# A change to a kernel

A Trainium2 kernel in Tile for eight cores. Each change is traced through the code before it is run; then its result is given, and at the end why.

## The inputs

From the reference program:

~~~python
kernel_name = 'mk_cond_seq_d2_seqx_r4_c72371'
~~~

The reference program's inputs, by name, type and shape, before any split over the cores:

~~~text
x: bfloat16 [8, 256, 256]
cond_2048: bfloat16 [8, 512]
mask_BxSx1_fk1: bfloat16 [8, 256, 1]
L0_cond_ln_g: bfloat16 [256]
L0_cond_ln_b: bfloat16 [256]
L0_cond_ada_w: bfloat16 [768, 512]
L0_cond_ada_b: bfloat16 [768]
L0_cond_in_proj_w: bfloat16 [1024, 256]
L0_cond_conv_w: bfloat16 [512, 4]
L0_cond_conv_b: bfloat16 [512]
L0_cond_x_proj_w: bfloat16 [96, 512]
L0_cond_dt_proj_w: bfloat16 [512, 64]
L0_cond_dt_proj_b: bfloat16 [512]
L0_cond_A_log: bfloat16 [512, 16]
L0_cond_D_param: bfloat16 [512]
L0_cond_out_proj_w: bfloat16 [256, 512]
L1_cond_ln_w: bfloat16 [256]
L1_cond_ln_b: bfloat16 [256]
L1_cond_Wq: bfloat16 [256, 256]
L1_cond_bq: bfloat16 [256]
L1_cond_Wk: bfloat16 [256, 256]
L1_cond_bk: bfloat16 [256]
L1_cond_Wv: bfloat16 [256, 256]
L1_cond_bv: bfloat16 [256]
L1_cond_W_emb: bfloat16 [512, 512]
L1_cond_b_emb: bfloat16 [512]
L1_cond_ln2_w: bfloat16 [256]
L1_cond_ln2_b: bfloat16 [256]
L1_cond_W_out: bfloat16 [256, 256]
L1_cond_b_out: bfloat16 [256]
~~~

## The kernel

This version passes the check below. Lines that stand in the diff are not repeated here, as marked.

~~~python
import numpy as np
import concourse.bass as bass
import concourse.tile as tile
from concourse import mybir
F32 = mybir.dt.float32
BF = mybir.dt.bfloat16
AF = mybir.ActivationFunctionType
OP = mybir.AluOpType
AX = mybir.AxisListType
PS = bass.MemoryType.PSUM
ET = mybir.EngineType
ALL = ("core_a", "core_b", "hbm")
def input_shard_spec():
    return {
        "x": (ALL, None, None),
        "cond_2048": (ALL, None),
        "mask_BxSx1_fk1": (ALL, None, None),
    }
def kernel(tc, ins, outs):
    nc = tc.nc
    out = outs[0]
    with (
        tc.tile_pool(name="const", bufs=1) as cp,
        tc.tile_pool(name="wk", bufs=2) as wk,
        tc.tile_pool(name="dram", bufs=1, space=bass.MemoryType.DRAM) as dp,
    ):
        with tc.manual_schedule(engines={ET.PE, ET.Activation, ET.DVE, ET.Pool, ET.SP}):
            mine = body(tc, ins, cp, wk, dp)
        every = cp.tile([128, 8, 512], BF, name="every")
        with tc.collective(replica_groups=[list(range(8))], shared_outs=[every[:]], sems=1) as cc:
            (recv,) = cc.sems
            inc = cc.remote_dma_broadcast_einops(every[:], mine[:], remote_sem=recv, repeat="R p f -> S p R f")
            cc.wait_inc(recv, inc, acquire=[every[:]])
        nc.sync.dma_start(out=out.rearrange("b (c p) d -> p b c d", p=128), in_=every[:].rearrange("p b (c d) -> p b c d", c=2))
def body(tc, ins, cp, wk, dp):
    nc = tc.nc
    pe, act, dve, pool, sp = nc.tensor, nc.scalar, nc.vector, nc.gpsimd, nc.sync
    x = ins["x"]
    cond = ins["cond_2048"]
    mask = ins["mask_BxSx1_fk1"]
    L0 = {k[len("L0_cond_"):]: v for k, v in ins.items() if k.startswith("L0_cond_")}
    L1 = {k[len("L1_cond_"):]: v for k, v in ins.items() if k.startswith("L1_cond_")}
    blk_np = np.kron(np.eye(4, dtype=np.float32), np.ones((32, 32), np.float32))
    hd_np = np.kron(np.eye(4, dtype=np.float32), np.ones((32, 1), np.float32))
    aff_np = np.zeros((128, 4), np.float32)
    aff_np[0] = (0.0, 1.0, 0, 0)
    aff_np[1] = (-1.0, 999424.0, 0, 0)
    aff_np[2] = (-1.0, 576.0, 0, 0)
    const_d = nc.inline_tensor(np.concatenate([blk_np, hd_np, aff_np], axis=1))
    act.preload_act_table_set("silu_and_others")
    warm = cp.tile([128, 512], BF, name="warm")
    dve.memset(warm[:], 0.0)
    ones_f = cp.tile([128, 128], BF, name="ones_f")
    dve.memset(ones_f[:], 1.0)
    ident = cp.tile([128, 128], BF, name="ident")
    pool.affine_select(out=ident[:], in_=ones_f[:], pattern=[[-1, 128]], base=0, channel_multiplier=1, compare_op=OP.is_equal, fill=0.0)
    x_sb = cp.tile([128, 2, 256], BF, name="x_sb")
    xr = x[0].rearrange("(c p) d -> p c d", p=128)
    sp.dma_start(out=x_sb[:], in_=xr)
    cbc = cp.tile([128, 512], BF, name="cbc")
    act.dma_start(out=cbc[:], in_=cond[0].partition_broadcast(128))
# ... lines 62 to 68 stand in the diff
    win = cp.tile([128, 8, 256], BF, name="win")
    winr = L0["in_proj_w"].rearrange("(k p) d -> p k d", p=128)
# ... lines 71 to 80 stand in the diff
    xpw = cp.tile([96, 512], BF, name="xpw")
    sp.dma_start(out=xpw[:], in_=L0["x_proj_w"][:, :])
    dpw = cp.tile([128, 4, 64], BF, name="dpw")
    sp.dma_start(out=dpw[:], in_=L0["dt_proj_w"].rearrange("(k p) r -> p k r", p=128))
    def row(src, n, name, eng=sp):
        t = cp.tile([1, n], BF, name=name)
        eng.dma_start(out=t[:], in_=src.rearrange("(o n) -> o n", o=1))
        return t
    dpb = row(L0["dt_proj_b"], 512, "dpb")
    alog = cp.tile([128, 4, 16], BF, name="alog")
    sp.dma_start(out=alog[:], in_=L0["A_log"].rearrange("(k p) n -> p k n", p=128))
    sp.dma_start(out=ada_w[:, 4:6, :], in_=adr[:, 4:6, :])
    dprm_b = cp.tile([128, 4], BF, name="dprm_b")
    sp.dma_start(out=dprm_b[:], in_=L0["D_param"].rearrange("(k p) -> p k", p=128))
    wout = cp.tile([128, 2, 512], BF, name="wout")
    sp.dma_start(out=wout[:], in_=L0["out_proj_w"].rearrange("(k p) d -> p k d", p=128))
    wemb = cp.tile([128, 4, 512], BF, name="wemb")
    neghalf = cp.tile([128, 2], F32, name="neghalf")
    pool.memset(neghalf[:], -0.5)
    a_t = [cp.tile([128, 16, 256], F32, name=f"a{i}") for i in range(2)]
    for t in a_t:
        dve.memset(t[:, :, 0:1], 0.0)
    xin = cp.tile([128, 4, 259], BF, name="xin")
    dve.memset(xin[:, :, 0:3], 0.0)
    va = cp.tile([128, 2, 2, 129], BF, name="va")
    dve.memset(va[:, :, :, 128:129], 1.0)
    ones_r = cp.tile([1, 256], BF, name="ones_r")
    dve.memset(ones_r[:], 1.0)
    kq3 = cp.tile([3, 256], BF, name="kq3")
    kb3 = cp.tile([3, 256], BF, name="kb3")
    dve.memset(kq3[:], 1.0)
    dve.memset(kb3[:], 1.0)
    eps = cp.tile([128, 1], F32, name="eps")
    pool.memset(eps[:], 1e-5)
    pro = tc.tile_pool(name="pro", bufs=7, space=PS)
    pp = pro.__enter__()
    prw = tc.tile_pool(name="prw", bufs=1, space=PS)
    pw = prw.__enter__()
    wps = pw.tile([128, 512], F32, name="wps")
    def warmup(n, t=None, w=512):
        for _ in range(n):
            pe.matmul((wps if t is None else t)[:, 0:w], lhsT=warm[:, 0:128], rhs=warm[:, 0:w], start=True, stop=True)
    warmup(9)
    sc = cp.tile([128, 512], BF, name="sc")
    act.activation(out=sc[:], in_=cbc[:], func=AF.Silu)
    ada = cp.tile([128, 6], F32, name="ada")
    junk = cp.tile([128, 512], BF, name="junk")
    junk2 = cp.tile([128, 512], BF, name="junk2")
    def ada_mm(k):
        dve.scalar_tensor_tensor(out=junk[:], in0=ada_w[:, k, :], scalar=1.0, in1=sc[:], op0=OP.mult, op1=OP.mult, accum_out=ada[:, k : k + 1])
    def ln_stats(src, mv, c):
        st = wk.tile([128, 6], F32, tag="bnst", name="bnst")
        dve.bn_stats(out=st[:], in_=src)
        dve.bn_aggr(out=mv[:, c, :], in_=st[:])
    mv0 = cp.tile([128, 2, 2], F32, name="mv0")
    rs0 = cp.tile([128, 2], F32, name="rs0")
    for c in range(2):
        ln_stats(x_sb[:, c, :], mv0, c)
    pool.tensor_scalar(out=rs0[:], in0=mv0[:, :, 1], scalar1=1e-5, scalar2=1.0, op0=OP.add, op1=OP.mult)
    pool.tensor_tensor(out=rs0[:], in0=rs0[:], in1=neghalf[:], op=OP.pow)
    junk3 = [cp.tile([128, 512], BF, name=f"junk3{i}") for i in range(3)]
    pool.tensor_tensor(out=junk3[0][:], in0=ada_w[:, 1, :], in1=sc[:], op=OP.mult)
    cdiag = cp.tile([128, 16, 128], BF, name="cdiag")
    cwf = conv_w[:].rearrange("p k c -> p (k c)")
    for g in range(2):
        pool.affine_select(out=cdiag[:, g * 8 : g * 8 + 8, :], in_=cwf[:, g * 8 : g * 8 + 8].rearrange("p (n o) -> p n o", o=1).broadcast_to([128, 8, 128]), pattern=[[0, 8], [-1, 128]], base=0, channel_multiplier=1, compare_op=OP.is_equal, fill=0.0)
    for i, k in enumerate((4, 5)):
        pool.tensor_tensor(out=junk3[1 + i][:], in0=ada_w[:, k, :], in1=sc[:], op=OP.mult)
    ddiag = cp.tile([128, 4, 128], BF, name="ddiag")
# ... lines 150 to 164 stand in the diff
    dve.tensor_add(adf[:], ada[:, 2:4], ada_b[:, 2:4])
    dve.scalar_tensor_tensor(out=s1[:], in0=adf[:], scalar=1.0, in1=ln_g, op0=OP.add, op1=OP.mult)
# ... lines 167 to 174 stand in the diff
            pe.transpose(xnT_ps[:, dk, c * 128 : (c + 1) * 128], xn[:, c, dk * 128 : (dk + 1) * 128], ident[:])
    winT = cp.tile([128, 2, 1024], BF, name="winT")
    tpx = pp.tile([128, 2, 512], BF, tag="p", name="tpx")
    for dk in range(2):
        for e in range(4):
            pe.transpose(tpx[:, dk, e * 128 : (e + 1) * 128], win[:, e, dk * 128 : (dk + 1) * 128], ident[:])
    act.activation(out=winT[:, :, 0:512], in_=tpx[:], func=AF.Copy)
# ... lines 182 to 191 stand in the diff
        for i in range(2):
            e = g * 2 + i
            for dk in range(2):
                pe.matmul(p[:, i, :], lhsT=winT[:, dk, e * 128 : (e + 1) * 128], rhs=xnT[:, dk, :], start=(dk == 0), stop=(dk == 1))
# ... lines 196 to 211 stand in the diff
        p = pp.tile([128, 256], F32, tag="p", name="p_c")
        for j in range(4):
            pe.matmul(p[:], lhsT=cdiag[:, k * 4 + j, :], rhs=xin[:, k, j : j + 256], start=(j == 0), stop=(j == 3))
        act.activation(out=u[:, k, :], in_=p[:], func=AF.Silu, bias=conv_b[:, k : k + 1])
    def zproj(g):
        p = pp.tile([128, 2, 256], F32, tag="p", name="p_z")
        for i in range(2):
            e = g * 2 + i
# ... lines 220 to 229 stand in the diff
    for k in range(4):
        pe.matmul(p_xd[:], lhsT=xpT[:, k, :], rhs=u[:, k, :], start=(k == 0), stop=(k == 3))
    p_bt = pp.tile([128, 2, 16], F32, tag="p", name="p_bt")
# ... lines 233 to 239 stand in the diff
    xdbl = cp.tile([96, 256], BF, name="xdbl")
    dve.tensor_copy(xdbl[0:64, :], p_xd[0:64, :])
    bt = cp.tile([128, 2, 16], F32, name="bt")
    dve.tensor_copy(bt[:], p_bt[:])
    dve.tensor_copy(xdbl[64:96, :], p_xd[64:96, :])
    cdr = dp.tile([16, 256], BF, name="cdr")
    sp.dma_start(out=cdr[:], in_=xdbl[80:96, :])
    crep = cp.tile([128, 16, 256], BF, name="crep")
    for g in range(4):
        sp.dma_start(out=crep[:, g * 4 : g * 4 + 4, :], in_=cdr[g * 4 : g * 4 + 4, :].partition_broadcast(128))
    sp.dma_start(out=wemb[:], in_=L1["W_emb"].rearrange("(k p) d -> p k d", p=128))
    const_f = cp.tile([128, 136], F32, name="const_f")
    sp.dma_start(out=const_f[:], in_=const_d[:, :])
    prow(rowsB, L1["ln_w"], 0, 2, sp)
    prow(rowsB, L1["ln_b"], 2, 2, sp)
    prow(rowsB, L1["ln2_w"], 4, 2, sp)
    prow(rowsB, L1["ln2_b"], 6, 2, sp)
    prow(rowsB, mask[0].rearrange("t o -> (t o)"), 8, 2, sp)
    prow(rowsB, L1["b_emb"], 10, 4, sp)
    sp.dma_start(out=kb3[0:1, :], in_=L1["bk"].rearrange("(o n) -> o n", o=1))
    for r in range(1, 3):
        sp.dma_start(out=kq3[r : r + 1, :], in_=mask[0].rearrange("t o -> o t"))
    bq = row(L1["bq"], 256, "bq")
    bv = row(L1["bv"], 256, "bv")
    bo = row(L1["b_out"], 256, "bo")
    w1 = {}
    for nm in ("Wk", "Wq", "Wv", "W_out"):
# ... lines 267 to 282 stand in the diff
    bd = cp.tile([128, 2, 16, 128], BF, name="bd")
    pdt = {}
    def dt_mm(k):
        p = pg.tile([128, 256], F32, tag="g", name="p_dt")
        pe.matmul(p[:], lhsT=dpT[:, k * 128 : (k + 1) * 128], rhs=xdbl[0:64, :], start=True, stop=False)
# ... lines 288 to 296 stand in the diff
        act.activation(out=t1[:], in_=t1[:], func=AF.Exp, scale=-1.0)
        act.activation(out=t1[:], in_=t1[:], func=AF.Ln, bias=1.0)
    def dt_fin(k):
        dve.scalar_tensor_tensor(out=dt[:, k, :], in0=pdt[k][:], scalar=0.0, in1=tsp[k][:], op0=OP.max, op1=OP.add)
    def dtu_mul(k, eng):
        eng.tensor_tensor(out=dtu[:, k, :], in0=dt[:, k, :], in1=u[:, k, :], op=OP.mult)
    def dtu_T(k, evict):
        tp = pg.tile([128, 2, 128], BF, tag="g", name="tp_dtu")
        for c in range(2):
            pe.transpose(tp[:, c, :], dtu[:, k, c * 128 : (c + 1) * 128], ident[:])
        evict(dtuT[:, :, k * 128 : (k + 1) * 128], tp[:])
    def bd_piece(n0, n):
        for c in range(2):
            pool.affine_select(out=bd[:, c, n0 : n0 + n, :], in_=bt[:, c, n0 : n0 + n].rearrange("p (n o) -> p n o", o=1).broadcast_to([128, n, 128]), pattern=[[0, n], [-1, 128]], base=0, channel_multiplier=1, compare_op=OP.is_equal, fill=0.0)
    def exps(k, ns):
        for n in ns:
# ... lines 313 to 335 stand in the diff
    x1 = cp.tile([128, 2, 256], F32, name="x1")
    woT = cp.tile([128, 4, 256], BF, name="woT")
    wog = cp.tile([128, 2, 512], BF, name="wog")
    ypd = {}
    S = {}
    def b_mm(k, g):
        bp = pb.tile([128, 4, 256], F32, tag="b", name="bp")
        for r in range(0, 4, 2):
# ... lines 344 to 355 stand in the diff
        ns = slice(g * 4 + lo, g * 4 + lo + n)
        eng.tensor_tensor(out=hc_t[k % 2][:, ns, :], in0=h_t[k % 2][:, ns, :], in1=crep[:, ns, :], op=OP.mult)
    def y_start(k):
        yp = py.tile([128, 256], F32, tag="y", name="yp")
        pe.matmul(yp[:], lhsT=ddiag[:, k, :], rhs=u[:, k, :], start=True, stop=False)
        ypd[k] = yp
    def y_warm(k, n=2):
        for _ in range(n):
            pe.matmul(ypd[k][:], lhsT=warm[:, 0:128], rhs=warm[:, 0:256], start=False, stop=False)
    def y_acc(k, ns):
        for n in ns:
            pe.matmul(ypd[k][:], lhsT=ident[:], rhs=hc_t[k % 2][:, n, :], start=False, stop=(n == 15))
    def y_gate(k, c=None):
        ts = slice(0, 256) if c is None else slice(c * 128, c * 128 + 128)
        dve.tensor_tensor(out=yg[:, k, ts], in0=ypd[k][:, ts], in1=zs[:, k, ts], op=OP.mult)
    def out_mm(k, p):
# ... lines 372 to 378 stand in the diff
            i = k * 4 + g
            last = k == 3 and g == 3
            if last:
                scan(k, g, bps[i], 0, 2)
                cmul(k, g, dve, 0, 2)
                scan(k, g, bps[i], 2, 2)
# ... lines 385 to 395 stand in the diff
                pk_, pg_ = (i - 1) // 4, (i - 1) % 4
                if pg_ == 0:
# ... lines 398 to 430 stand in the diff
                            pe.matmul(p[:, e : e + 1], lhsT=wemb[:, kk, e * 128 : (e + 1) * 128], rhs=scol[:, kk : kk + 1], start=(kk == 0), stop=(kk == 3))
                    S["emb_p"] = p
# ... lines 433 to 438 stand in the diff
                emb = cp.tile([128, 4], F32, name="emb")
                s2 = cp.tile([128, 2], F32, name="s2")
                b2 = cp.tile([128, 2], F32, name="b2")
                dve.tensor_add(emb[:], S["emb_p"][:], colB[:, 10:14])
                dve.scalar_tensor_tensor(out=s2[:], in0=emb[:, 0:2], scalar=1.0, in1=colB[:, 4:6], op0=OP.add, op1=OP.mult)
                dve.scalar_tensor_tensor(out=b2[:], in0=emb[:, 0:2], scalar=1.0, in1=colB[:, 6:8], op0=OP.add, op1=OP.mult)
                dve.tensor_add(b2[:], b2[:], emb[:, 2:4])
                dve.tensor_scalar(out=kq3[:], in0=kq3[:], scalar1=const_f[0:3, 132:133], scalar2=const_f[0:3, 133:134], op0=OP.add, op1=OP.mult)
    p_x1 = []
    for c in range(2):
        p_x1.append(pg.tile([128, 256], F32, tag="g", name="p_x1"))
        for k in range(3):
            pe.matmul(p_x1[c][:], lhsT=yg[:, k, c * 128 : (c + 1) * 128], rhs=woT[:, k, :], start=(k == 0), stop=False)
    y_warm(3, 2)
    y_acc(3, range(12, 16))
    l1w, l1b, mcf = colB[:, 0:2], colB[:, 2:4], colB[:, 8:10]
    for c in range(2):
# ... lines 456 to 467 stand in the diff
    xn1T = cp.tile([128, 2, 256], BF, name="xn1T")
    warmup(8, wp2, 256)
    for c in range(2):
        dve.tensor_add(x1[:, c, :], p_x1[c][:], x_sb[:, c, :])
# ... lines 472 to 497 stand in the diff
        pe.matmul(pk2[c][:], lhsT=kq3[:, CS[c]], rhs=kb3[:], start=False, stop=False)
    nkm = cp.tile([128, 2], F32, name="nkm")
    kdiag = cp.tile([128, 2, 128], BF, name="kdiag")
# ... lines 501 to 548 stand in the diff
    rs2 = cp.tile([128, 2], F32, name="rs2")
    y2 = cp.tile([128, 2, 256], BF, name="y2")
    hT = cp.tile([128, 2, 256], BF, name="hT")
    mine = cp.tile([128, 512], BF, name="mine")
    pys = []
    for c in range(2):
        p = pg.tile([128, 2, 132], F32, tag="g", name="p_y")
        for j in range(2):
            pe.matmul(p[:, j, :], lhsT=qe[:, j, CS[c]], rhs=att[:, j, :], start=True, stop=True)
        pys.append(p)
    warmup(12, wp2, 256)
    for c in range(2):
        p = pys[c]
        dve.reciprocal(qrs[:, c, :].rearrange("p (j h) -> p j h", j=2), p[:, :, 128:132])
        for j in range(2):
            dve.tensor_tensor(out=yn[:, c, CS[j]].rearrange("p (h e) -> p h e", e=32), in0=p[:, j, 0:128].rearrange("p (h e) -> p h e", e=32), in1=qrs[:, c, j * 4 : j * 4 + 4].rearrange("p (h o) -> p h o", o=1).broadcast_to([128, 4, 32]), op=OP.mult)
# ... lines 565 to 583 stand in the diff
~~~

## The check

Each version is built for the chip and then run in the instruction-level simulator with its race detector on. The run must end, and the outputs must be finite and agree with the reference within bounds. A version can fail by a data race, a semaphore race, a deadlock, NaN or inf, wrong values, a read of memory that it has not written, or a refusal by the build. The simulator fills memory that was never written with NaN and refuses most reads of bytes that still belong to an earlier tile. Tile gives a tile its slot at its first write; tiles of one tag take their slots in the order in which the code first writes them, while other ready work may be reordered; a deadlock over slots is found when the kernel is built.

## Change 1, to the kernel above

~~~diff
--- before.py
+++ after.py
@@ -62,7 +62,8 @@
     ada_w = cp.tile([128, 6, 512], BF, name="ada_w")
     adr = L0["ada_w"].rearrange("(k p) c -> p k c", p=128)
     sp.dma_start(out=ada_w[:, 2:4, :], in_=adr[:, 2:4, :])
-    rowsA = cp.tile([18, 128], BF, name="rowsA")
+    rowsA = cp.tile([10, 128], BF, name="rowsA")
+    rowsC = cp.tile([8, 128], BF, name="rowsC")
     rowsB = cp.tile([18, 128], BF, name="rowsB")
     def prow(t, src, off, k, eng):
         eng.dma_start(out=t[off : off + k, :], in_=src.rearrange("(k p) -> k p", p=128))
@@ -71,10 +72,10 @@
     prow(rowsA, L0["ada_b"], 0, 6, act)
     sp.dma_start(out=ada_w[:, 0:2, :], in_=adr[:, 0:2, :])
     sp.dma_start(out=win[:, 0:4, :], in_=winr[:, 0:4, :])
-    prow(rowsA, L0["ln_g"], 6, 2, pool)
-    prow(rowsA, L0["ln_b"], 8, 2, pool)
-    prow(rowsA, L0["conv_b"], 10, 4, pool)
-    prow(rowsA, cond[0], 14, 4, pool)
+    prow(rowsA, L0["ln_g"], 6, 2, act)
+    prow(rowsA, L0["ln_b"], 8, 2, act)
+    prow(rowsC, L0["conv_b"], 0, 4, pool)
+    prow(rowsC, cond[0], 4, 4, pool)
     conv_w = cp.tile([128, 4, 4], BF, name="conv_w")
     sp.dma_start(out=conv_w[:], in_=L0["conv_w"].rearrange("(k p) c -> p k c", p=128))
     sp.dma_start(out=win[:, 4:8, :], in_=winr[:, 4:8, :])
@@ -150,15 +151,15 @@
     pool.affine_select(out=ddiag[:], in_=dprm_b[:].rearrange("p (n o) -> p n o", o=1).broadcast_to([128, 4, 128]), pattern=[[0, 4], [-1, 128]], base=0, channel_multiplier=1, compare_op=OP.is_equal, fill=0.0)
     ada_mm(2)
     ada_mm(3)
-    pk_ps = pp.tile([128, 18], BF, tag="p", name="pk_ps")
-    cols = cp.tile([128, 18], F32, name="cols")
-    pe.transpose(pk_ps[:], rowsA[:], ident[0:18, 0:18])
+    ada_mm(0)
+    xn = cp.tile([128, 2, 256], BF, name="xn")
+    for c in range(2):
+        dve.tensor_scalar(out=xn[:, c, :], in0=x_sb[:, c, :], scalar1=mv0[:, c, 0:1], scalar2=rs0[:, c : c + 1], op0=OP.subtract, op1=OP.mult)
+    pk_ps = pp.tile([128, 10], BF, tag="p", name="pk_ps")
+    cols = cp.tile([128, 10], F32, name="cols")
+    pe.transpose(pk_ps[:], rowsA[:], ident[0:10, 0:10])
     dve.tensor_copy(cols[:], pk_ps[:])
     ada_b, ln_g, ln_b = cols[:, 0:6], cols[:, 6:8], cols[:, 8:10]
-    conv_b, ccol = cols[:, 10:14], cols[:, 14:18]
-    xn = cp.tile([128, 2, 256], BF, name="xn")
-    for c in range(2):
-        dve.tensor_scalar(out=xn[:, c, :], in0=x_sb[:, c, :], scalar1=mv0[:, c, 0:1], scalar2=rs0[:, c : c + 1], op0=OP.subtract, op1=OP.mult)
     s1 = cp.tile([128, 2], F32, name="s1")
     b1 = cp.tile([128, 2], F32, name="b1")
     adf = cp.tile([128, 2], F32, name="adf")
@@ -167,8 +168,11 @@
     dve.scalar_tensor_tensor(out=b1[:], in0=adf[:], scalar=1.0, in1=ln_b, op0=OP.add, op1=OP.mult)
     dve.tensor_add(b1[:], b1[:], ada_b[:, 0:2])
     act.activation(out=junk3[0][:], in_=junk3[0][:], func=AF.Copy, accum_out=ada[:, 1:2])
-    ada_mm(0)
     dve.tensor_add(b1[:], b1[:], ada[:, 0:2])
+    pc_ps = pp.tile([128, 8], BF, tag="p", name="pc_ps")
+    colsC = cp.tile([128, 8], F32, name="colsC")
+    conv_b, ccol = colsC[:, 0:4], colsC[:, 4:8]
+    warmup(6)
     xnT_ps = pp.tile([128, 2, 256], BF, tag="p", name="xnT_ps")
     for dk in range(2):
         for c in range(2):
@@ -182,10 +186,14 @@
     xnT = cp.tile([128, 2, 256], BF, name="xnT")
     act.activation(out=xnT[:, 0, :], in_=xnT_ps[:, 0, :], func=AF.Identity, scale=s1[:, 0:1], bias=b1[:, 0:1])
     dve.tensor_scalar(out=xnT[:, 1, :], in0=xnT_ps[:, 1, :], scalar1=s1[:, 1:2], scalar2=b1[:, 1:2], op0=OP.mult, op1=OP.add)
+    pe.transpose(pc_ps[:], rowsC[:], ident[0:8, 0:8])
+    dve.tensor_copy(colsC[:], pc_ps[:])
     tpz = pp.tile([128, 2, 512], BF, tag="p", name="tpz")
     for dk in range(2):
         for e in range(4):
             pe.transpose(tpz[:, dk, e * 128 : (e + 1) * 128], win[:, 4 + e, dk * 128 : (dk + 1) * 128], ident[:])
+    dve.tensor_copy(winT[:, 0, 512:1024], tpz[:, 0, :])
+    act.activation(out=winT[:, 1, 512:1024], in_=tpz[:, 1, :], func=AF.Copy)
     p_x = []
     for g in range(2):
         p = pp.tile([128, 2, 256], F32, tag="p", name="p_x")
@@ -196,16 +204,8 @@
         p_x.append(p)
     dve.tensor_copy(xin[:, 0:2, 3:259], p_x[0][:])
     act.activation(out=xin[:, 2:4, 3:259], in_=p_x[1][:], func=AF.Copy)
-    dve.tensor_copy(winT[:, :, 512:1024], tpz[:])
     xpT = cp.tile([128, 4, 96], BF, name="xpT")
-    tpxp = pp.tile([128, 4, 96], BF, tag="p", name="tp_xp")
-    for k in range(4):
-        pe.transpose(tpxp[:, k, :], xpw[:, k * 128 : (k + 1) * 128], ident[0:96, 0:96])
     dpT = cp.tile([64, 512], BF, name="dpT")
-    tpdp = pp.tile([64, 512], BF, tag="p", name="tp_dp")
-    for k in range(4):
-        pe.transpose(tpdp[:, k * 128 : (k + 1) * 128], dpw[:, k, :], ident[:])
-    act.activation(out=xpT[:], in_=tpxp[:], func=AF.Copy)
     u = cp.tile([128, 4, 256], BF, name="u")
     zs = cp.tile([128, 4, 256], BF, name="zs")
     def conv(k):
@@ -220,10 +220,18 @@
             for dk in range(2):
                 pe.matmul(p[:, i, :], lhsT=winT[:, dk, 512 + e * 128 : 512 + (e + 1) * 128], rhs=xnT[:, dk, :], start=(dk == 0), stop=(dk == 1))
         act.activation(out=zs[:, g * 2 : g * 2 + 2, :], in_=p[:], func=AF.Silu)
+    zproj(0)
+    zproj(1)
     conv(0)
     conv(1)
+    tpxp = pp.tile([128, 4, 96], BF, tag="p", name="tp_xp")
+    for k in range(4):
+        pe.transpose(tpxp[:, k, :], xpw[:, k * 128 : (k + 1) * 128], ident[0:96, 0:96])
+    dve.tensor_copy(xpT[:], tpxp[:])
+    tpdp = pp.tile([64, 512], BF, tag="p", name="tp_dp")
+    for k in range(4):
+        pe.transpose(tpdp[:, k * 128 : (k + 1) * 128], dpw[:, k, :], ident[:])
     dve.tensor_copy(dpT[:], tpdp[:])
-    zproj(0)
     conv(2)
     conv(3)
     p_xd = pp.tile([96, 256], F32, tag="p", name="p_xd")
@@ -233,7 +241,6 @@
     for c in range(2):
         for k in range(4):
             pe.matmul(p_bt[:, c, :], lhsT=u[:, k, c * 128 : (c + 1) * 128], rhs=xpT[:, k, 64:80], start=(k == 0), stop=(k == 3))
-    zproj(1)
     scol = cp.tile([128, 4], BF, name="scol")
     act.activation(out=scol[:], in_=ccol, func=AF.Silu)
     act.preload_act_table_set("natural_log_exp_and_others")
@@ -267,16 +274,14 @@
         w1[nm] = cp.tile([128, 2, 256], BF, name=nm)
         sp.dma_start(out=w1[nm][:], in_=L1[nm].rearrange("(k p) d -> p k d", p=128))
     acol = cp.tile([128, 4, 16], F32, name="acol")
-    act.activation(out=acol[:], in_=alog[:], func=AF.Exp)
-    dve.tensor_scalar_mul(acol[:], acol[:], -1.0)
     prw.__exit__(None, None, None)
     pro.__exit__(None, None, None)
-    pbm = tc.tile_pool(name="pb", bufs=2, space=PS, reuse_waits="tile")
-    pb = pbm.__enter__()
     pgm = tc.tile_pool(name="pg", bufs=3, space=PS, reuse_waits="tile")
     pg = pgm.__enter__()
     pym = tc.tile_pool(name="py", bufs=1, space=PS, reuse_waits="tile")
     py = pym.__enter__()
+    pbm = tc.tile_pool(name="pb", bufs=2, space=PS, reuse_waits="tile")
+    pb = pbm.__enter__()
     dt = cp.tile([128, 4, 256], F32, name="dt")
     dtu = cp.tile([128, 4, 256], BF, name="dtu")
     dtuT = cp.tile([128, 2, 512], BF, name="dtuT")
@@ -288,9 +293,12 @@
         pe.matmul(p[:], lhsT=dpb[:, k * 128 : (k + 1) * 128], rhs=ones_r[:], start=False, stop=True)
         pdt[k] = p
     tsp = {}
-    def dt_abs(k):
+    def dt_abs(k, on_dve=False):
         t1 = wk.tile([128, 256], F32, tag="sp1", name="sp1")
-        act.activation(out=t1[:], in_=pdt[k][:], func=AF.Abs)
+        if on_dve:
+            dve.scalar_tensor_tensor(out=t1[:], in0=pdt[k][:], scalar=-1.0, in1=pdt[k][:], op0=OP.mult, op1=OP.min)
+        else:
+            act.activation(out=t1[:], in_=pdt[k][:], func=AF.Abs)
         tsp[k] = t1
     def dt_act(k):
         t1 = tsp[k]
@@ -313,23 +321,24 @@
             act.activation(out=a_t[k % 2][:, n, 1:256], in_=dt[:, k, 1:256], func=AF.Exp, scale=acol[:, k, n : n + 1])
     dt_mm(0)
     dt_mm(1)
-    dt_abs(0)
-    dt_act(0)
+    dt_abs(0, True)
+    act.activation(out=tsp[0][:], in_=tsp[0][:], func=AF.Exp)
+    act.activation(out=acol[:], in_=alog[:], func=AF.Exp)
+    act.activation(out=tsp[0][:], in_=tsp[0][:], func=AF.Ln, bias=1.0)
     for n in range(2):
         for c in range(2):
             dve.tensor_scalar_mul(bd[:, c, n, :], ident[:], bt[:, c, n : n + 1])
+    dve.tensor_scalar_mul(acol[:], acol[:], -1.0)
     dt_fin(0)
     dt_abs(1)
     bd_piece(2, 2)
     for g in range(1, 4):
         bd_piece(g * 4, 4)
-    exps(0, range(0, 4))
+    exps(0, range(0, 6))
     dtu_mul(0, dve)
     dtu_T(0, dve.tensor_copy)
     dt_act(1)
-    exps(0, range(4, 16))
-    for i, k in enumerate((4, 5)):
-        act.activation(out=junk3[1 + i][:], in_=junk3[1 + i][:], func=AF.Copy, accum_out=ada[:, k : k + 1])
+    exps(0, range(6, 16))
     yg = cp.tile([128, 4, 256], BF, name="yg")
     h_t = [cp.tile([128, 16, 256], BF, name=f"h{i}") for i in range(2)]
     hc_t = [cp.tile([128, 16, 256], BF, name=f"hc{i}") for i in range(2)]
@@ -344,12 +353,13 @@
             for c in range(2):
                 pe.matmul(bp[:, r : r + 2, c * 128 : (c + 1) * 128], lhsT=dtuT[:, c, k * 128 : (k + 1) * 128], rhs=bd[:, c, g * 4 + r : g * 4 + r + 2, :], start=True, stop=True)
         return bp
-    def scan(k, g, bp, lo=0, n=4):
+    def scan(k, g, bp, lo=0, n=4, blo=None):
+        blo = lo if blo is None else blo
         ns = slice(g * 4 + lo, g * 4 + lo + n)
         dve.tensor_tensor_scan(
             out=h_t[k % 2][:, ns, :].rearrange("p n t -> p (n t)"),
             data0=a_t[k % 2][:, ns, :].rearrange("p n t -> p (n t)"),
-            data1=bp[:, lo : lo + n, :].rearrange("p n t -> p (n t)"),
+            data1=bp[:, blo : blo + n, :].rearrange("p n t -> p (n t)"),
             initial=0.0, op0=OP.mult, op1=OP.add,
         )
     def cmul(k, g, eng, lo=0, n=4):
@@ -372,7 +382,12 @@
         for c in range(2):
             pe.matmul(p[:, c, :], lhsT=yg[:, k, c * 128 : (c + 1) * 128], rhs=woT[:, k, :], start=(k == 0), stop=(k == 3))
     bps = {}
-    bps[0] = b_mm(0, 0)
+    first = []
+    for r in range(2):
+        bp = pg.tile([128, 2, 256], F32, tag="g", name="bpf")
+        for c in range(2):
+            pe.matmul(bp[:, :, c * 128 : (c + 1) * 128], lhsT=dtuT[:, c, 0:128], rhs=bd[:, c, r * 2 : r * 2 + 2, :], start=True, stop=True)
+        first.append(bp)
     bps[1] = b_mm(0, 1)
     for k in range(4):
         for g in range(4):
@@ -385,11 +400,13 @@
                 cmul(k, g, dve, 2, 2)
             elif i == 0:
                 for lo in (0, 2):
-                    scan(k, g, bps[i], lo, 2)
+                    scan(k, g, first[lo // 2], lo, 2, 0)
                     cmul(k, g, pool, lo, 2)
             else:
                 scan(k, g, bps[i])
                 cmul(k, g, pool)
+            if g == 0 and k < 2:
+                dt_mm(k + 2)
             if i + 2 < 16:
                 bps[i + 2] = b_mm((i + 2) // 4, (i + 2) % 4)
             if i >= 1:
@@ -398,33 +415,31 @@
                     y_start(pk_)
                 y_warm(pk_)
                 y_acc(pk_, range(pg_ * 4, pg_ * 4 + 4))
+            if i == 0:
+                dt_fin(1)
+                dtu_mul(1, pool)
+                dtu_T(1, act.copy)
             if g == 0:
                 if k < 3:
-                    dt_fin(k + 1)
-                    dtu_mul(k + 1, pool)
-                    dtu_T(k + 1, act.copy)
-                    exps(k + 1, range(0, 8))
+                    exps(k + 1, range(0, 6))
+                if k < 2:
+                    dt_abs(k + 2)
+                    dt_act(k + 2)
+            if g == 1:
+                if k >= 1:
+                    y_gate(k - 1)
+                if k < 3:
+                    exps(k + 1, range(6, 16))
+                if k < 2:
+                    dt_fin(k + 2)
                 if k == 0:
+                    for j_, k_ in enumerate((4, 5)):
+                        act.activation(out=junk3[1 + j_][:], in_=junk3[1 + j_][:], func=AF.Copy, accum_out=ada[:, k_ : k_ + 1])
+                if k == 1:
                     ada_g = cp.tile([128, 2], F32, name="ada_g")
                     dve.tensor_add(ada_g[:], ada[:, 4:6], ada_b[:, 4:6])
                     for e in range(2):
                         dve.tensor_scalar_mul(wog[:, e, :], wout[:, e, :], ada_g[:, e : e + 1])
-            if g == 1:
-                if k >= 1:
-                    y_gate(k - 1)
-                if k < 2:
-                    dt_mm(k + 2)
-                    dt_abs(k + 2)
-                    dt_act(k + 2)
-                if k < 3:
-                    exps(k + 1, range(8, 16))
-                if k == 0:
-                    tp = pg.tile([128, 4, 256], BF, tag="g", name="tp_wo")
-                    for kk in range(4):
-                        for e in range(2):
-                            pe.transpose(tp[:, kk, e * 128 : (e + 1) * 128], wog[:, e, kk * 128 : (kk + 1) * 128], ident[:])
-                    act.activation(out=woT[:], in_=tp[:], func=AF.Copy)
-                if k == 1:
                     p = pg.tile([128, 4], F32, tag="g", name="p_emb")
                     for e in range(4):
                         for kk in range(4):
@@ -433,6 +448,16 @@
                     p = pg.tile([128, 14], BF, tag="g", name="p_colB")
                     pe.transpose(p[:], rowsB[0:14, :], ident[0:14, 0:14])
                     S["colB_p"] = p
+                if k == 2:
+                    tp = pg.tile([128, 4, 256], BF, tag="g", name="tp_wo")
+                    for kk in range(4):
+                        for e in range(2):
+                            pe.transpose(tp[:, kk, e * 128 : (e + 1) * 128], wog[:, e, kk * 128 : (kk + 1) * 128], ident[:])
+                    act.activation(out=woT[:], in_=tp[:], func=AF.Copy)
+            if g == 2 and k < 2:
+                dtu_mul(k + 2, pool)
+            if g == 3 and k < 2:
+                dtu_T(k + 2, act.copy)
             if g == 2 and k == 1:
                 colB = cp.tile([128, 14], F32, name="colB")
                 act.copy(colB[:], S["colB_p"][:])
@@ -456,12 +481,14 @@
         y_gate(3, c)
         pe.matmul(p_x1[c][:], lhsT=yg[:, 3, c * 128 : (c + 1) * 128], rhs=woT[:, 3, :], start=False, stop=True)
     CS = [slice(0, 128), slice(128, 256)]
-    pym.__exit__(None, None, None)
-    wym = tc.tile_pool(name="wy", bufs=1, space=PS, reuse_waits="tile")
-    wy = wym.__enter__()
-    wp2 = wy.tile([128, 512], F32, name="wp2")
+    pbm.__exit__(None, None, None)
+    pem = tc.tile_pool(name="pe", bufs=4, space=PS, reuse_waits="tile")
+    pep = pem.__enter__()
+    wp2 = py.tile([128, 256], F32, tag="y", name="wp2")
     def et(shape, name, dt_=F32):
-        return pb.tile(shape, dt_, tag="b", name=name)
+        return pep.tile(shape, dt_, tag="e", name=name)
+    def gt(shape, name, dt_=F32):
+        return pg.tile(shape, dt_, tag="g", name=name)
     mv1 = cp.tile([128, 2, 2], F32, name="mv1")
     rs1 = cp.tile([128, 2], F32, name="rs1")
     xn1 = cp.tile([128, 2, 256], BF, name="xn1")
@@ -472,26 +499,26 @@
         ln_stats(x1[:, c, :], mv1, c)
         act.activation(out=rs1[:, c : c + 1], in_=mv1[:, c, 1:2], func=AF.Ln, bias=eps[:])
         act.activation(out=rs1[:, c : c + 1], in_=rs1[:, c : c + 1], func=AF.Exp, scale=-0.5)
-    tpn2 = et([128, 2, 2, 512], "tp_xn1", BF)
+    tpn2 = [et([128, 2, 128], "tp_xn1", BF) for _ in range(2)]
     for c in range(2):
         dve.tensor_scalar(out=xn1[:, c, :], in0=x1[:, c, :], scalar1=mv1[:, c, 0:1], scalar2=rs1[:, c : c + 1], op0=OP.subtract, op1=OP.mult)
     for c in range(2):
         for dk in range(2):
-            pe.transpose(tpn2[:, c, dk, 0:128], xn1[:, c, CS[dk]], ident[:])
+            pe.transpose(tpn2[c][:, dk, :], xn1[:, c, CS[dk]], ident[:])
         warmup(2, wp2, 256)
-        act.activation(out=xn1T[:, 0, CS[c]], in_=tpn2[:, c, 0, 0:128], func=AF.Identity, scale=l1w[:, 0:1], bias=l1b[:, 0:1])
-        dve.tensor_scalar(out=xn1T[:, 1, CS[c]], in0=tpn2[:, c, 1, 0:128], scalar1=l1w[:, 1:2], scalar2=l1b[:, 1:2], op0=OP.mult, op1=OP.add)
-    pk = et([128, 2, 512], "pk")
-    for j in range(2):
-        for dk in range(2):
-            pe.matmul(pk[:, j, 0:256], lhsT=w1["Wk"][:, dk, CS[j]], rhs=xn1T[:, dk, :], start=(dk == 0), stop=False)
-        pe.matmul(pk[:, j, 0:256], lhsT=kb3[:, CS[j]], rhs=kq3[:], start=False, stop=True)
-    pq = et([128, 2, 512], "pq")
-    for c in range(2):
-        for dk in range(2):
-            pe.matmul(pq[:, c, 0:256], lhsT=xn1T[:, dk, CS[c]], rhs=w1["Wq"][:, dk, :], start=(dk == 0), stop=False)
-        pe.matmul(pq[:, c, 0:256], lhsT=ones_r[:, 0:128], rhs=bq[:], start=False, stop=True)
-    pk2 = [pg.tile([128, 256], F32, tag="g", name="pk2") for _ in range(2)]
+        act.activation(out=xn1T[:, 0, CS[c]], in_=tpn2[c][:, 0, :], func=AF.Identity, scale=l1w[:, 0:1], bias=l1b[:, 0:1])
+        dve.tensor_scalar(out=xn1T[:, 1, CS[c]], in0=tpn2[c][:, 1, :], scalar1=l1w[:, 1:2], scalar2=l1b[:, 1:2], op0=OP.mult, op1=OP.add)
+    pk = [et([128, 256], "pk") for _ in range(2)]
+    for j in range(2):
+        for dk in range(2):
+            pe.matmul(pk[j][:], lhsT=w1["Wk"][:, dk, CS[j]], rhs=xn1T[:, dk, :], start=(dk == 0), stop=False)
+        pe.matmul(pk[j][:], lhsT=kb3[:, CS[j]], rhs=kq3[:], start=False, stop=True)
+    pq = [et([128, 256], "pq") for _ in range(2)]
+    for c in range(2):
+        for dk in range(2):
+            pe.matmul(pq[c][:], lhsT=xn1T[:, dk, CS[c]], rhs=w1["Wq"][:, dk, :], start=(dk == 0), stop=False)
+        pe.matmul(pq[c][:], lhsT=ones_r[:, 0:128], rhs=bq[:], start=False, stop=True)
+    pk2 = [gt([128, 256], "pk2") for _ in range(2)]
     for c in range(2):
         for dk in range(2):
             pe.matmul(pk2[c][:], lhsT=xn1T[:, dk, CS[c]], rhs=w1["Wk"][:, dk, :], start=(dk == 0), stop=False)
@@ -501,48 +528,50 @@
     nqm = cp.tile([128, 2, 8], BF, name="nqm")
     nqx = cp.tile([128, 2, 8, 32], BF, name="nqx")
     for j in range(2):
-        dve.tensor_reduce(out=nkm[:, j : j + 1], in_=pk[:, j, 0:256], axis=AX.X, op=OP.max, negate=True)
+        dve.tensor_reduce(out=nkm[:, j : j + 1], in_=pk[j][:], axis=AX.X, op=OP.max, negate=True)
     for j in range(2):
         dve.tensor_scalar_mul(kdiag[:, j, :], ident[:], nkm[:, j : j + 1])
     for c in range(2):
-        dve.tensor_reduce(out=nqm[:, c, :], in_=pq[:, c, 0:256].rearrange("p (h e) -> p h e", e=32), axis=AX.X, op=OP.max, negate=True)
+        dve.tensor_reduce(out=nqm[:, c, :], in_=pq[c][:].rearrange("p (h e) -> p h e", e=32), axis=AX.X, op=OP.max, negate=True)
     for c in range(2):
         dve.tensor_copy(nqx[:, c, :, :], nqm[:, c, :].rearrange("p (h o) -> p h o", o=1).broadcast_to([128, 8, 32]))
+    pv = [gt([128, 256], "pv"), et([128, 256], "pv")]
+    for c in range(2):
+        for dk in range(2):
+            pe.matmul(pv[c][:], lhsT=xn1T[:, dk, CS[c]], rhs=w1["Wv"][:, dk, :], start=(dk == 0), stop=False)
+        pe.matmul(pv[c][:], lhsT=ones_r[:, 0:128], rhs=bv[:], start=False, stop=True)
+        act.activation(out=va[:, c, :, 0:128], in_=pv[c][:].rearrange("p (j l) -> p j l", j=2), func=AF.Copy, scale=mcf[:, c : c + 1])
     for c in range(2):
         for j in range(2):
             pe.matmul(pk2[c][:, CS[j]], lhsT=ones_f[:], rhs=kdiag[:, j, :], start=False, stop=(j == 1))
     ke = cp.tile([128, 2, 256], BF, name="ke")
     for c in range(2):
         act.activation(out=ke[:, c, :], in_=pk2[c][:], func=AF.Exp)
-    pv = et([128, 2, 512], "pv")
-    for c in range(2):
-        for dk in range(2):
-            pe.matmul(pv[:, c, 0:256], lhsT=xn1T[:, dk, CS[c]], rhs=w1["Wv"][:, dk, :], start=(dk == 0), stop=False)
-        pe.matmul(pv[:, c, 0:256], lhsT=ones_r[:, 0:128], rhs=bv[:], start=False, stop=True)
-        act.activation(out=va[:, c, :, 0:128], in_=pv[:, c, 0:256].rearrange("p (j l) -> p j l", j=2), func=AF.Copy, scale=mcf[:, c : c + 1])
-    pq2 = et([128, 2, 512], "pq2")
-    for j in range(2):
-        for dk in range(2):
-            pe.matmul(pq2[:, j, 0:256], lhsT=w1["Wq"][:, dk, CS[j]], rhs=xn1T[:, dk, :], start=(dk == 0), stop=False)
-        pe.matmul(pq2[:, j, 0:256], lhsT=bq[:, CS[j]], rhs=ones_r[:], start=False, stop=False)
-        for c in range(2):
-            pe.matmul(pq2[:, j, CS[c]], lhsT=nqx[:, c, j * 4 : j * 4 + 4, :].rearrange("p h e -> p (h e)"), rhs=ident[:], start=False, stop=(c == 1))
+    pq2 = [et([128, 256], "pq2") for _ in range(2)]
+    for j in range(2):
+        for dk in range(2):
+            pe.matmul(pq2[j][:], lhsT=w1["Wq"][:, dk, CS[j]], rhs=xn1T[:, dk, :], start=(dk == 0), stop=False)
+        pe.matmul(pq2[j][:], lhsT=bq[:, CS[j]], rhs=ones_r[:], start=False, stop=False)
+    for j in range(2):
+        for c in range(2):
+            pe.matmul(pq2[j][:, CS[c]], lhsT=nqx[:, c, j * 4 : j * 4 + 4, :].rearrange("p h e -> p (h e)"), rhs=ident[:], start=False, stop=(c == 1))
     qe = cp.tile([128, 2, 256], BF, name="qe")
     for j in range(2):
-        act.activation(out=qe[:, j, :], in_=pq2[:, j, 0:256], func=AF.Exp)
+        act.activation(out=qe[:, j, :], in_=pq2[j][:], func=AF.Exp)
     act.preload_act_table_set("silu_and_others")
-    pa = et([128, 2, 512], "pa")
     krs = cp.tile([128, 2], F32, name="krs")
     att = cp.tile([128, 2, 132], BF, name="att")
+    pa = []
     for j in range(2):
         pool.tensor_copy(att[:, j, 128:132], const_f[:, 128:132])
-        for c in range(2):
-            pe.matmul(pa[:, j, 0:129], lhsT=ke[:, c, CS[j]], rhs=va[:, c, j, :], start=(c == 0), stop=(c == 1))
+        pa.append(et([128, 129], "pa"))
+        for c in range(2):
+            pe.matmul(pa[j][:], lhsT=ke[:, c, CS[j]], rhs=va[:, c, j, :], start=(c == 0), stop=(c == 1))
     warmup(4, wp2, 256)
     for j in range(2):
-        dve.reciprocal(krs[:, j : j + 1], pa[:, j, 128:129])
-    for j in range(2):
-        dve.scalar_tensor_tensor(out=att[:, j, 0:128], in0=pa[:, j, 0:128], scalar=krs[:, j : j + 1], in1=const_f[:, 0:128], op0=OP.mult, op1=OP.mult)
+        dve.reciprocal(krs[:, j : j + 1], pa[j][:, 128:129])
+    for j in range(2):
+        dve.scalar_tensor_tensor(out=att[:, j, 0:128], in0=pa[j][:, 0:128], scalar=krs[:, j : j + 1], in1=const_f[:, 0:128], op0=OP.mult, op1=OP.mult)
     yn = cp.tile([128, 2, 256], F32, name="yn")
     qrs = cp.tile([128, 2, 8], F32, name="qrs")
     mv2 = cp.tile([128, 2, 2], F32, name="mv2")
@@ -565,19 +594,19 @@
         ln_stats(yn[:, c, :], mv2, c)
         pool.tensor_scalar(out=rs2[:, c : c + 1], in0=mv2[:, c, 1:2], scalar1=1e-5, scalar2=1.0, op0=OP.add, op1=OP.mult)
         pool.tensor_tensor(out=rs2[:, c : c + 1], in0=rs2[:, c : c + 1], in1=neghalf[:, 0:1], op=OP.pow)
-    tpo = et([128, 2, 2, 512], "tp_y2", BF)
-    po = et([128, 2, 512], "p_o")
+    tpo = [et([128, 2, 128], "tp_y2", BF) for _ in range(2)]
+    po = [et([128, 256], "p_o") for _ in range(2)]
     for c in range(2):
         dve.tensor_scalar(out=y2[:, c, :], in0=yn[:, c, :], scalar1=mv2[:, c, 0:1], scalar2=rs2[:, c : c + 1], op0=OP.subtract, op1=OP.mult)
         for dk in range(2):
-            pe.transpose(tpo[:, c, dk, 0:128], y2[:, c, CS[dk]], ident[:])
-        for dk in range(2):
-            act.activation(out=hT[:, dk, CS[c]], in_=tpo[:, c, dk, 0:128], func=AF.Silu, scale=s2[:, dk : dk + 1], bias=b2[:, dk : dk + 1])
-    for c in range(2):
-        pe.matmul(po[:, c, 0:256], lhsT=ones_r[:, 0:128], rhs=bo[:], start=True, stop=False)
+            pe.transpose(tpo[c][:, dk, :], y2[:, c, CS[dk]], ident[:])
+        for dk in range(2):
+            act.activation(out=hT[:, dk, CS[c]], in_=tpo[c][:, dk, :], func=AF.Silu, scale=s2[:, dk : dk + 1], bias=b2[:, dk : dk + 1])
+    for c in range(2):
+        pe.matmul(po[c][:], lhsT=ones_r[:, 0:128], rhs=bo[:], start=True, stop=False)
         for j in range(2):
-            pe.matmul(po[:, c, 0:256], lhsT=hT[:, j, CS[c]], rhs=w1["W_out"][:, j, :], start=False, stop=(j == 1))
-        dve.tensor_tensor(out=mine[:, c * 256 : (c + 1) * 256], in0=po[:, c, 0:256], in1=x1[:, c, :], op=OP.add)
-    for m in (wym, pgm, pbm):
+            pe.matmul(po[c][:], lhsT=hT[:, j, CS[c]], rhs=w1["W_out"][:, j, :], start=False, stop=(j == 1))
+        dve.tensor_tensor(out=mine[:, c * 256 : (c + 1) * 256], in0=po[c][:], in1=x1[:, c, :], op=OP.add)
+    for m in (pem, pym, pgm):
         m.__exit__(None, None, None)
     return mine
~~~

### Trace

1. The diff in order.
- `rowsA` shrinks to 10 rows, and new `rowsC` [8,128] takes `conv_b` and `cond`. `ln_g` and `ln_b` move to the act queue.
- The prologue moves `ada_mm(0)` and `xn`. It adds `pc_ps` (tag "p") and `colsC`.
- `winT` eviction is split. `zproj`, `tpxp` and `tpdp` move.
- `acol` moves. PSUM pools reopen as pg, py, pb.
- `dt_abs` gains a DVE form, and `dt_act(0)` is unrolled.
- The first `bps[0]` becomes two "g" tiles `bpf`, and `scan` gains `blo`.
- In the loop, `dt_mm`, `dt_fin`, `dtu_mul`, `dtu_T`, `exps`, `wog` and `tp_wo` are rescheduled.
- In the tail, pb becomes `pem` (4 slots, tag "e"), `wp2` uses tag "y", and two-bank tiles become lists.

2. Rows and columns. `ada_b` fills rows 0:6, `ln_g` 6:8 and `ln_b` 8:10, so all 10 rows are written before `pe.transpose(pk_ps[:], rowsA[:], ident[0:10, 0:10])`. `rowsC` gets 0:4 and 4:8. `colsC` is written by `dve.tensor_copy(colsC[:], pc_ps[:])` ahead of `conv(0)` and `scol`, its readers through `conv_b` and `ccol`. Every renamed byte has a writer.

3. Prologue values. `ada_mm(0)` writes `ada[:,0:1]`, and act writes column 1 before `dve.tensor_add(b1[:], b1[:], ada[:, 0:2])`. `xn` needs `mv0` and `rs0`, both produced earlier. `winT[:, 0, 512:1024]` and `winT[:, 1, 512:1024]` together cover the old write, and `zproj` follows. `xpT` is written before `p_xd`, and `dpT` before `dt_mm(0)`. This closes.

4. PSUM space. pg takes 3 banks, py 1, and pb 2 × 4096 bytes = 4 banks, which makes 8. After pb closes, `pem` takes 4 one-bank slots. The closing order `(pem, pym, pgm)` is last opened, first closed. The banks fit.

5. Do the two `bpf` tiles deadlock with the three "g" slots? First writes are p_dt0, p_dt1, tp_dtu0, bpf0, bpf1. `dt_fin(0)` frees p_dt0 and the DVE copy in `dtu_T(0)` frees tp_dtu0, both ahead of the scans. p_dt1 stays until `dt_fin(1)`, which follows both first scans on DVE. A strict rotation would give bpf1 the slot of p_dt1 and close a cycle: PE waits for `dt_fin(1)`, which sits behind a scan of bpf1. The slot allocator takes from a free pool, so bpf1 can take the slot of tp_dtu0. On that reading there is no cycle.

6. The next "g" tiles. At i=0, `dt_mm(2)` takes a slot once a first scan ends. `dtu_T(1)` needs one more, freed by the other scan or by `dt_fin(1)`. At k=0,g=3 tp_dtu2 finds p_dt2 already finished at g=1. At k=1,g=1 p_emb and p_colB come after tp_dtu2 is evicted, with p_dt3 ending at `dt_fin(3)`. At k=2,g=1 tp_wo needs one slot. The last two p_x1 need two. None of these waits on a later user of itself.

7. Loop data. `b_mm(1,0)` is issued at i=2, after `dtu_T(1)` at i=0. `b_mm(2,0)` is issued at i=6, after `dtu_T(2)` at i=3. `b_mm(3,0)` is issued at i=10, after `dtu_T(3)` at i=7. `exps(2)` at i=4 follows `dt_fin(2)` at i=1. The sixteen states are covered by 0:6 and 6:16. `tsp[2]` reuses the slot of `tsp[0]`, freed by `dt_fin(0)`. `ada[:,4:6]` is filled at k=0,g=1 and read at k=1,g=1; `wog` follows it, and `tp_wo` comes at k=2. The order holds.

8. `scan(k, g, first[lo // 2], lo, 2, 0)` reads `bp[:, 0:2, :]` of a [128,2,256] tile while `ns` keeps states 0:2 and 2:4. The shapes agree at 512 elements.

9. The `acol` order. Act writes `acol` between Exp and Ln of `tsp[0]`. DVE negates it before `dt_fin(0)`, and `exps(0)` comes later. Tile's tracked dependencies order the engines, so this closes.

10. The new operand form in `dt_abs(0, True)`: `dve.scalar_tensor_tensor(out=t1[:], in0=pdt[k][:], scalar=-1.0, in1=pdt[k][:], op0=OP.mult, op1=OP.min)`. `pdt[0]` is `p_dt`, a tile of `pg` with `space=PS`. Both tensor inputs therefore lie in PSUM. Is that legal on VectorE? The Trainium skill's page on PSUM says a VectorE instruction may take at most one tensor input from PSUM, and that a second is read as zeros with no error reported. Neither listed exception applies: `in1` is a [128,256] tensor rather than a pointer scalar, and the opcode is not a match pair.

11. What the illegal form would compute. The intent is min(-x, x) = -|x|, then Exp, then Ln with bias 1. With `in1` as zeros, t1 = min(-x, 0). For x = -4 this gives t1 = 0, so `dt_fin(0)` yields 0 + ln 2 = 0.693 instead of 0.018. For x = +4, t1 = -4 as intended. Channels 0:128 with negative x would carry finite wrong step sizes. The old path, `act.activation(..., func=AF.Abs)`, had one PSUM input, and so does `dt_fin`, whose `in1` is `tsp[k]` in SBUF. The new line is the only two-PSUM-input instruction found.

12. The tail. "e" first writes are tpn2 ×2, pk ×2, pq ×2, pv[1], pq2 ×2, pa ×2, then tpo ×2 and po ×2. pq follows the xn1T evictions. pv[1] and pq2 follow the DVE reductions of pk and pq, which precede on DVE. pa follows the va reads. "g" holds pk2 ×2 and pv[0], three slots, with the p_x1 tiles released by the `x1` adds. `wp2` follows the last `y_gate(3, c)`. Each accumulation group has its own bank, so no start clears another's bits. No cycle appears.

13. Weighing. Data order, rows and bank count close. The slot question in step 5 closes on the free pool. The fault met first is the two-PSUM-input instruction, present on every schedule. A build that enforces the operand rule would refuse it; without that, the zeros of step 11 would give wrong values. The forecast is a refusal by the build on the operands of `dt_abs(0, True)`, with wrong values as the next likeliest outcome.

Verdict before the run: the build refuses it (chance of passing: 30 in 100).

### Result

The version was refused by the build.

~~~text
AssertionError: scalar_tensor_tensor: in0 and in1 cannot both be in PSUM; an instruction reads at most one non-scalar input from PSUM (copy one to SBUF first)
~~~

## Trying a fix

Step 10 found it: the message's `in0 and in1` are both `pdt[k][:]`, the PSUM tile `p_dt`, in `dt_abs(0, True)`. The repair puts the negated copy in SBUF, where `t1` already lies, and keeps the negative absolute value on DVE.

~~~diff
--- before.py
+++ after.py
@@ -297,5 +297,6 @@
         t1 = wk.tile([128, 256], F32, tag="sp1", name="sp1")
         if on_dve:
-            dve.scalar_tensor_tensor(out=t1[:], in0=pdt[k][:], scalar=-1.0, in1=pdt[k][:], op0=OP.mult, op1=OP.min)
+            dve.tensor_scalar_mul(t1[:], pdt[k][:], -1.0)
+            dve.tensor_tensor(out=t1[:], in0=pdt[k][:], in1=t1[:], op=OP.min)
         else:
             act.activation(out=t1[:], in_=pdt[k][:], func=AF.Abs)
~~~

Each of the two DVE instructions reads one PSUM tensor, and their result is min(x, -x), which the unscaled Exp of `tsp[0]` needs. No tile or slot is added, and `p_dt` is still released by `dt_fin(0)`. The refusal may have hidden a fault: `bpf` shares three "g" slots with p_dt1, which stays live past both first scans. A free pool gives bpf1 the slot of tp_dtu0, so a pass is the likelier outcome. Chance of passing: 77 in 100.

The patched version passed the check.

The run confirms that the refusal is gone and that no deadlock over slots followed. It does not show which slot the second `bpf` tile took, and the patched version was not run on a chip. The patch cures the fault for the check: each new instruction reads one PSUM tensor, and `t1` is still -|x|, computed on DVE. It gives up the single-instruction form, since two DVE instructions now do that work.

## Why change 1 failed

The builder allows a VectorE instruction one non-scalar input from PSUM, the limit that the Trainium skill's PSUM page gives. Before the change, `act.activation(out=t1[:], in_=pdt[k][:], func=AF.Abs)` had a single tensor input, so the limit could not be broken. `dt_fin` reads `pdt[k]` too, but pairs it with `tsp[k]`, which lies in SBUF.

On a chip. The build refuses this version, so no program exists and nothing reaches a chip.

The trace in hindsight. The forecast was right. Step 10 decided it, by placing both inputs in `pg` and applying the one-PSUM-input limit. Step 11's arithmetic recounts correctly: x = -4 gives 0.693 against 0.018, though it describes a program that was never built.

Step 12 is false in "Each accumulation group has its own bank, so no start clears another's bits": the `p_y` tile takes two `start=True` matmuls, one per `j`, in one bank, so the second clears the first's bits. It does no damage, since each group is a single matmul. Step 12's list of "g" tiles, `pk2` ×2 and `pv[0]`, also leaves out the two `p_y` tiles. They take slots freed by the `ke` and `va` reads, so no cycle follows.

Step 5 rested on a reading of the slot allocator. The patched version keeps the `bpf` tiles and the three "g" slots, so its pass rules out the feared deadlock for the build and the simulator, without showing which slot was taken. The doubts over slots, order and banks in steps 6 to 9 and 12 are settled likewise.

To carry over. For a VectorE instruction with two tensor inputs, such as one that replaces an activation reading a PSUM tile, trace each tensor input to its pool and count those in PSUM; a pointer scalar does not count. Using the same PSUM tile as `in0` and `in1` already counts as two.
